# A change to a kernel

A Trainium2 kernel in raw Bass. Each change is traced through the code before it is run; then its result is given, and at the end why.

## The inputs

From the reference program:

~~~python
kernel_name = 'mk_vit_tower_d2_tok_img512_r4_e273f9'
~~~

The reference program's inputs, by name, type and shape:

~~~text
x: float32 [128, 2, 104, 104]
L0_tok_gamma: float32 [10, 104, 104]
L0_tok_beta: float32 [10, 104, 104]
L0_tok_W: float32 [128, 10, 8, 8]
L0_tok_b: float32 [128]
L0_attn_positions: float32 [256, 128]
L0_attn_scales: float32 [256]
L0_attn_values: float32 [256, 128]
L0_attn_W_out: float32 [128, 128]
L0_attn_b_out: float32 [128]
L0_ffn_weight: float32 [128, 128]
L1_ffn_router_w: float32 [64, 128]
L1_ffn_bias: float32 [64]
L1_ffn_shared_w_gate: float32 [2, 64, 128]
L1_ffn_shared_w_up: float32 [2, 64, 128]
L1_ffn_shared_w_down: float32 [2, 128, 64]
L1_ffn_w_gate: float32 [64, 64, 128]
L1_ffn_w_up: float32 [64, 64, 128]
L1_ffn_w_down: float32 [64, 128, 64]
~~~

## The kernel

This version passes the check below. Parts that the changes do not touch are left out, as marked.

~~~python
from contextlib import ExitStack
import concourse.bass as bass
from concourse import mybir
ALU = mybir.AluOpType
ACT = mybir.ActivationFunctionType
AX = mybir.AxisListType
F32 = mybir.dt.float32
BF16 = mybir.dt.bfloat16
I32 = mybir.dt.int32
RMAX = bass.bass_isa.ReduceOp.max
B, CH, S, PATCH, HP = 128, 2, 104, 8, 4
NI = S // PATCH
T = NI * NI
# ... lines 14 to 17 left out
TG = 4
# ... lines 19 to 27 left out
NE, F, TOPK = 64, 64, 6
CAP = int(N * TOPK * 2.0 / NE)
CR = -(-CAP // 128) * 128 + 128
ZR = NE * CR
# ... lines 32 to 34 left out
XW = XB + 2
NY = T * TOPK
# ... lines 37 to 41 left out
M0 = (TOPK * EARLY - NE + 1) // TG * TG
NT = -(-(TOPK * T + NE - 1) // TG) * TG
Q0, NQ = M0 // TG, NT // TG
QS = -(-(TOPK * EARLY + NE) // TG)
SUMS = QS + 10
def after(eng, sem, value):
    if not isinstance(value, int) or value > 0:
# ... lines 49 to 62 left out
def do_parts(parts, first, stop, slots, period, i, u):
    for lag, fn in parts:
        g = period * i + (u - lag)
        if not isinstance(g, int) or first <= g < stop:
            fn(g, (u - lag) % slots, (period // slots) * i + (u - lag) // slots)
def pipeline(eng, first, stop, parts, slots=2, begin=None, end=None):
    longest = max(lag for lag, _ in parts)
# ... lines 70 to 75 left out
def weave(eng, begin, end, stop, parts, slots, start, sums, sums_stop):
    period = 2 * EVERY
    longest = max(lag for lag, _ in parts)
    def do(i, u):
        s = period * i + u
        if (u - start) % EVERY == 0:
            c = (u - start) // EVERY
            if not isinstance(s, int) or start <= s < start + EVERY * sums_stop:
                do_parts(sums, 0, GSTEPS[0][1], 2, 2, i, c)
        do_parts(parts, 0, stop, slots, period, i, u)
    stretch(eng, begin, end, start + EVERY * (max(lag for lag, _ in sums) + 2),
# ... lines 87 to 89 left out
def braid(eng, begin, end, late, parts, r_first, r_stop):
    nb, period = B // 2, 6
    def do(i, u):
        third, m = (u - late) % 3, (u - late) // 3
        c = 2 * m + (third == 2)
        for kind, lag, fn in parts:
            if kind == 'b':
                g = period * i + (u - lag)
                if not isinstance(g, int) or 0 <= g < nb + (lag == 0 and fn.__name__ == "roots"):
                    fn(g, (u - lag) % 2, 3 * i + (u - lag) // 2)
            elif third != 1:
                g = 4 * i + (c - lag)
                if not isinstance(g, int) or r_first <= g < r_stop:
# ... lines 103 to 108 left out
def tiles_of(g, total=T):
    return min(TG, total - TG * g) if isinstance(g, int) else TG
def build(nc, io):
# ... lines 112 to 116 left out
    ytk = dram("ytk", (128 * NY, D))
    gbd = dram("gbd", (2, T * D))
    xed = dram("xed", (ZR + 128, XW))
# ... lines 120 to 123 left out
        def sem(name):
            return ctx.enter_context(nc.semaphore(name))
# ... lines 126 to 131 left out
        before = sb("before", [128, 128])
# ... lines 133 to 143 left out
def front(nc, io, sb0, bank, wide, c, h1d, gbd, ytk):
    used = []
    def sem(name):
        used.append(nc.alloc_semaphore(name=name))
        return used[-1]
    with ExitStack() as ctx:
# ... lines 150 to 225 left out
        with nc.Block() as block:
            @block.sync
            def _(sp):
# ... lines 229 to 248 left out
            def _(g):
# ... lines 250 to 266 left out
            def edges(v, sign, dst, link):
                at = dst
                for w0 in (0, S - HP):
                    link(v.tensor_reduce(part[:, at:at + 1], img[:, :, :, w0:w0 + HP], AX.XYZ, ALU.add))
                    at += 1
                for r0 in (0, S - HP):
                    link(v.tensor_reduce(part[:, at:at + 1], img[:, :, r0:r0 + HP, :], AX.XYZ, ALU.add))
                    at += 1
                for w0 in (0, S - HP):
                    for r0 in (0, S - HP):
                        link(v.tensor_reduce(part[:, at:at + 1], img[:, :, r0:r0 + HP, w0:w0 + HP], AX.XYZ, ALU.add))
                        at += 1
# ... lines 279 to 285 left out
            def _(v):
# ... lines 287 to 330 left out
            def _(a):
# ... lines 332 to 340 left out
            def _(pe):
# ... lines 342 to 402 left out
        with nc.Block() as block:
            @block.sync
            def _(sp):
# ... lines 406 to 412 left out
                def clear(g, slot, rnd):
                    nj = tiles_of(g)
                    sp.dma_start(ytz[:, bass.ds(TG * TOPK * D * g, nj * TOPK * D)].rearrange("p (j n) -> p j n", n=768),
# ... lines 416 to 427 left out
            def _(p):
# ... lines 429 to 447 left out
            def _(pe):
# ... lines 449 to 492 left out
            def _(a):
# ... lines 494 to 539 left out
            def _(v):
                def stats(src, dst6, dst2, nj, done6, done2, g):
# ... lines 542 to 545 left out
                    v.nop(nofuse=True)
# ... lines 547 to 587 left out
                def copy_eT(g, slot, rnd):
# ... lines 589 to 594 left out
                    else:
                        v.nop(nofuse=True).then_inc(eT_high, 1)
# ... lines 597 to 667 left out
def back(nc, io, sb0, sem, bank, wide, c, h1d, h3d, h4d, xed, ytk, out):
    ident, identb, ones, onesb = c["ident"], c["identb"], c["ones"], c["onesb"]
    before, beforeb, wq, fscale = c["before"], c["beforeb"], c["wq"], c["fscale"]
    NB = B // 2
    GR = GA
    ES = 4
# ... lines 674 to 691 left out
    xr = sb("xr", [128, 4, TG, XW])
    xrk = xr[:, :, :, :].bitcast(BF16)
# ... lines 694 to 699 left out
    it = sb("it", [NE + 1, M0])
# ... lines 701 to 732 left out
    mvd = sb_early("mvd", [128, TG, 2])
    rc = sb_early("rc", [128, TG])
    xec = sb_early("xec", [128, TG])
    hfc = sb_early("hfc", [128, TG])
    x4T = sb_early("x4T", [128, TG, D])
    lo = sb_early("lo", [128, TG, NE + 2])
    lr = sb_early("lr", [128, TG, NE + 2])
    t8 = sb_early("t8", [128, TG, 8])
    top1 = sb_early("top1", [128, 2, TG])
    slotm = sb_early("slotm", [128, TG, NE])
    valid = sb_early("valid", [128, TG, NE])
    dest = sb_early("dest", [128, TG, NE])
    dk = sb_early("dk", [128, TG, 8])
    zk = sb_early("zk", [128, TG, TOPK])
    idxs = sb_early("idxs", [128, 4, TG, TOPK], I32)
    ex = sb_early("ex", [128, TG, NE])
    zz = sb_early("zz4", [128, TG])
    s6 = sb_early("s6", [128, TG])
    den = sb_early("den", [128, TG])
    rden = sb_early("rden", [128, TG])
    th = sb_early("th", [128, TG, 2 * F])
    sa = sb_early("sa", [128, TG, 2 * F])
    hs = sb_early("hs", [128, TG, 2 * F])
    hsT = sb_early("hsT", [128, TG, D])
    early.close()
    xin = xr
    xeT = sb("xeT", [128, 2, TG, 128])
    the = sb("the", [128, 2, TG, F])
    ae = sb("ae", [128, TG, F])
    hh = sb("hh", [128, 2, TG, F])
    hT = sb("hT", [F, 2, TG, 128])
    yo = sb("yo", [128, ES, TG, D])
    gd = sb("gd", [128, ES, TG])
    idxy = sb("idxy", [128, ES, TG], I32)
    yg = sb("yg", [128, 2, TG, TOPK, D])
    h4s, ot = h3s, h4
    n = {}
    for name in ("s_wt", "s_c", "s_c2", "s_z", "s_half",
                 "bnb", "mvb_r", "xea_r", "xq_r", "q_r", "xqb_r", "qt_done", "xqT_r", "ffn_done", "h2_r", "bnc",
                 "mvc_r", "xeb_r", "sd_r", "root_r", "xn_r", "xt_done2", "xnT_r", "s_done", "e_r", "pv_done", "rzb_r", "h3_r",
                 "bnd", "mvd_r", "rsc", "x4_r", "x4t_done", "x4T_r", "lo_done", "gate_done", "up_done", "lo_r", "top_r",
                 "rep_r", "mask_r", "nl_r", "cum_done", "slot_r", "valid_r", "dest0_r", "dest_r", "taken_r",
                 "dk_r", "zk_r", "idx_r", "rank_r", "base_r", "token_r", "ex_r", "em_r", "s6_r", "den_r", "rden_r", "row_r",
                 "th_r", "sa_r", "hs_r", "hst_done", "hsT_r", "sh_done", "h4_r",
                 "first_v", "first_p", "early_v", "early_p", "late_v", "late_p", "tab_ready", "tail_z",
                 "xet_done", "xeT_r", "geu_done", "the_r", "ae_r", "hh_r", "ht_done", "hT_r", "dn_done", "gd_r", "idxy_r", "yo_r",
                 "add1_r", "add2_r", "add3_r", "ot_r"):
        n[name] = sem(name)
    h1_in = [sem(f"h1_in{i}") for i in range(2)]
# ... lines 782 to 790 stand in the diff
    pQT = bank[0][:, 0:256].bitcast(BF16)
    pF = pX = bank[1]
    pS0, pS1 = bank[2], bank[3]
    pP, rA = wide[0][:, 0:512], wide[0][:, 512:1024]
    rB, rC = wide[1][:, 0:512], wide[1][:, 512:1024]
    LATE = 7
    CUT = place_of(GSTEPS[0][1], LATE) + 1
    SPAN = [(0, CUT, LATE), (CUT, place_of(GA, LATE + 1) + 1, LATE + 1)]
    WEIGHTS = 16 * 7
    eT_ = (bank[0], bank[2])
    eG = (bank[1], bank[3])
    eH = (wide[0][:, 0:512], wide[0][:, 512:1024])
    eO = (wide[1][:, 0:512], wide[1][:, 512:1024])
    SP, PE, DVE = mybir.EngineType.SP, mybir.EngineType.PE, mybir.EngineType.DVE
    with nc.Block() as block:
        @block.gpsimd
        def _(p):
            p.memset(zrow[:, 0:XB], 0.0)
            p.memset(zrow[:, XB:XW], OUTSIDE).then_inc(n["s_c"], 1)
            p.memset(xe[:, :], 1.0).then_inc(n["s_half"], 1)
            p.memset(h1s[:, :, :, :], 0.0).then_inc(n["s_c"], 1)
            p.memset(lo[:, :, :], BIG)
            p.memset(taken[:, :], 0.0)
            p.memset(col[:, :], 0.0)
            p.iota(eiota[:, :], [[0, 2]], base=0, channel_multiplier=1)
            p.iota(tokeni[:, :], [[0, 1]], base=0, channel_multiplier=NY)
            p.iota(iiota[:, :], [[128, M0]], base=0, channel_multiplier=0).then_inc(n["s_c"], 1)
            def scatter(g, slot, rnd):
                nj = tiles_of(g)
                p.wait_ge(n["row_r"], g + 1)
                p.wait_ge(n["rank_r"], g + 1)
                p.wait_ge(n["base_r"], g + 1)
                p.wait_ge(n["idx_r"], g + 1)
# ... lines 824 to 840 stand in the diff
        def _(sp):
            def load_h1(g, slot, rnd):
                after(sp, n["h2_r"], g - 1)
                src = h1d[bass.ds(2 * g, 2), :, :].rearrange("b t d -> t b d")
                sp.dma_start(h1s[:, slot, 0:4:2, :], src[0:HALF[0]]).then_inc(h1_in[slot], 16)
                sp.dma_start(h1s[0:HALF[1], slot, 1:4:2, :], src[HALF[0]:T]).then_inc(h1_in[slot], 16)
            def store_h3(g, slot, rnd):
                sp.wait_ge(n["h3_r"], g + 1)
                dst = h3d[bass.ds(2 * T * g, 2 * T), :].rearrange("(b t) d -> t b d", t=T)
                sp.dma_start(dst[0:HALF[0]], h3[:, slot, 0:4:2, :]).then_inc(h3_out[slot], 16)
                sp.dma_start(dst[HALF[0]:T], h3[0:HALF[1], slot, 1:4:2, :]).then_inc(h3_out[slot], 16)
            sp.wait_ge(n["s_c"], 3)
            sp.dma_start(wgu[:, :, :], io["wgu"]).then_inc(n["s_wt"], 16)
            sp.dma_start(wdt[:, :, :], io["wdt"]).then_inc(n["s_wt"], 16)
            sp.dma_start(rbias[:, :], io["rbias"].rearrange("o e -> (o e)").partition_broadcast(128)).then_inc(n["s_wt"], 16)
            for dst, src in ((rwt, "rwt"), (sgu, "sgu"), (sdt, "sdt")):
                sp.dma_start(dst[:, :], io[src]).then_inc(n["s_wt"], 16)
            sp.dma_start(xed[ZR:ZR + 128, :], zrow[:, :]).then_inc(n["s_wt"], 16)
            def load_h3(g, slot, rnd):
                nj = tiles_of(g)
                last = 3 * (slot // 2) + 2 + slot % 2
                for p in range(2):
                    stored = 3 * rnd + (last - p) // 2 + 1
                    sp.wait_ge(h3_out[p], 32 * (min(stored, NB // 2) if isinstance(stored, int) else stored))
                after(sp, n["h4_r"], g - 3)
                sp.dma_start(h3s[:, slot, 0:nj, :],
                             h3d[bass.ds(TG * 128 * g, nj * 128), :].rearrange("(j p) d -> p j d", p=128))\
                    .then_inc(h3_in[slot], 16)
            def store_h4(g, slot, rnd):
                nj = tiles_of(g)
                sp.wait_ge(n["h4_r"], g + 1)
                sp.dma_start(h4d[bass.ds(TG * 128 * g, nj * 128), :].rearrange("(j p) d -> p j d", p=128),
                             h4[:, slot, 0:nj, :]).then_inc(h4_out[slot], 16)
            braid(sp, 0, place_of(GR + 2, LATE - 1) + 1, LATE - 1,
                  [('b', 0, load_h1), ('b', 3, store_h3), ('r', 3, halves(store_h4)), ('r', 0, load_h3)], 0, GR)
            def load_rows(q, slot, rnd):
                rows = entries(SP, tin, TG * q, TG, ZR)
                after(sp, n["xet_done"], q - ES + 1)
                after(sp, n["idxy_r"], q - ES + 1)
                for j, row in enumerate(rows):
                    sp.dma_start(xin[:, slot, j, :], xed[bass.ds(row, 128), :]).then_inc(xin_in[slot], 16)
            def load_y(g, slot, rnd):
                nj = tiles_of(g)
                after(sp, n["ot_r"], g - 1)
                sp.dma_start(yg[:, slot, 0:nj, :, :],
                             ytk[:, :].rearrange("(p t k) d -> p t k d", p=128, k=TOPK)[:, bass.ds(TG * g, nj), :, :])\
                    .then_inc(yg_in[slot], 16)
                sp.dma_start(h4s[:, slot, 0:nj, :],
                             h4d[bass.ds(TG * 128 * g, nj * 128), :].rearrange("(j p) d -> p j d", p=128))\
                    .then_inc(h4_in[slot], 16)
            def store_out(g, slot, rnd):
                nj = tiles_of(g)
                sp.wait_ge(n["ot_r"], g + 1)
                sp.dma_start(out[bass.ds(TG * 128 * g, nj * 128), :].rearrange("(j p) d -> p j d", p=128),
# ... lines 895 to 904 stand in the diff
            pipeline(sp, 0, NQ, rows, ES, end=2 * ES)
            for e in range(0, NE, 4):
                for row in entries(SP, ttail, e, 4, ZR - 128):
                    sp.dma_start(xed[bass.ds(row, 128), :], zrow[:, :]).then_inc(n["tail_z"], 16)
            pipeline(sp, 0, NQ, rows, ES, begin=2 * ES, end=Q0)
            sp.wait_ge(n["tail_z"], 16 * NE)
            pipeline(sp, 0, NQ, rows, ES, begin=Q0, end=SUMS)
            spread_up_to(QS)
            sp.wait_ge(h4_out[0], 16 * (-(-GR // 2)))
            sp.wait_ge(h4_out[1], 16 * (GR // 2))
            move_sums = [(0, load_y), (2, store_out)]
            weave(sp, SUMS, NQ, NQ, rows, ES, SUMS, move_sums, NS)
            spread_up_to(NQ)
            pipeline(sp, 0, GR, move_sums, begin=NS)
            sp.wait_ge(ot_out[0], 16 * (-(-GR // 2)))
            sp.wait_ge(ot_out[1], 16 * (GR // 2))
        @block.tensor
        def _(pe):
            pe.wait_ge(n["s_wt"], WEIGHTS)
            pe.wait_ge(n["s_c"], 3)
            def turn_q(g, slot, rnd):
                pe.wait_ge(n["xqb_r"], g + 1)
                after(pe, n["xqT_r"], g)
                for j in range(4):
                    last = pe.transpose(pQT[:, j * D:(j + 1) * D], xqb[:, j, :], identb[:, :])
                last.then_inc(n["qt_done"], 1)
            def ffn(g, slot, rnd):
                pe.wait_ge(n["xqT_r"], g + 1)
                after(pe, n["xnT_r"], g)
                for j in range(4):
                    last = pe.matmul(pF[:, j * D:(j + 1) * D], xqT[:, j, :], wq[:, :], start=True, stop=True)
                last.then_inc(n["ffn_done"], 1)
            def turn_x(g, slot, rnd):
                pe.wait_ge(n["xn_r"], g + 1)
                after(pe, n["xnT_r"], g)
                for i in range(2):
                    for h, m in enumerate(HALF):
                        last = pe.transpose(pX[:, 256 * i + 128 * h:256 * i + 128 * h + m],
                                            xn[0:m, slot, 2 * i + h, :], ident[0:m, 0:m])
                last.then_inc(n["xt_done2"], 1)
            def scores(g, slot, rnd):
                pe.wait_ge(n["xnT_r"], g + 1)
                after(pe, n["e_r"], 2 * g)
                for i in range(2):
                    for h, m in enumerate(HALF):
                        dst = (pS0, pS1)[h][0:m, 256 * i:256 * i + T]
                        last = pe.matmul(dst, xnT[:, i, 128 * h:128 * h + m], xnT[:, i, 0:T], start=True, stop=True)
                last.then_inc(n["s_done"], 1)
            def mix(g, slot, rnd):
# ... lines 954 to 962 left out
            def turn_r(g, slot, rnd):
                pe.wait_ge(n["x4_r"], g + 1)
                after(pe, n["h4_r"], g)
                for j in range(tiles_of(g)):
                    last = pe.transpose(rA[:, j * 128:(j + 1) * 128], xr[:, slot, j, 0:D], ident[:, :])
# ... lines 968 to 1015 left out
            def up(q, slot, rnd):
# ... lines 1017 to 1019 left out
                pe.nop(nofuse=True)
# ... lines 1021 to 1024 left out
            def turn_hh(q, slot, rnd):
                pe.wait_ge(n["hh_r"], q + 1)
                after(pe, n["hT_r"], q - 1)
                pe.nop(nofuse=True)
# ... lines 1029 to 1031 left out
            def down(q, slot, rnd):
# ... lines 1033 to 1035 left out
                pe.nop(nofuse=True)
# ... lines 1037 to 1081 left out
            pipeline(pe, 0, NQ, [(0, turn_e), (1, up), (3, down), (2, turn_hh)], ES)
        @block.scalar
        def _(a):
# ... lines 1085 to 1097 left out
                after(a, n["rzb_r"], g - 1)
                for h, (e, ps, m) in enumerate(((e0, pS0, HALF[0]), (e1, pS1, HALF[1]))):
                    for i in range(2):
                        last = a.activation(e[0:m, i, 0:T], ps[0:m, 256 * i:256 * i + T], ACT.Exp, scale=SCALE,
                                            accum_out=zsum[0:m, slot, 2 * i + h:2 * i + h + 1])
                    last.then_inc(n["e_r"], 1)
            def roots(s_, slot, rnd):
                if not isinstance(s_, int) or s_ < NB:
                    a.wait_ge(n["xea_r"], s_ + 1)
                after(a, n["xeb_r"], s_)
                after(a, n["root_r"], s_)
                a.activation(sd[:, :], xe[:, :], ACT.Sqrt, bias=c["eps_ln"][:, :]).then_inc(n["sd_r"], 1)
            a.wait_ge(n["s_half"], 3)
            def copy_x4(g, slot, rnd):
                nj = tiles_of(g)
                a.wait_ge(n["x4t_done"], g + 1)
                after(a, n["up_done"], g)
                a.activation(x4T[:, 0:nj, :].rearrange("p j d -> p (j d)"), rA[:, 0:nj * 128], ACT.Copy)\
                    .then_inc(n["x4T_r"], 1)
            def tanh(g, slot, rnd):
                nj = tiles_of(g)
                a.wait_ge(n["gate_done"], g + 1)
                after(a, n["sa_r"], g)
                a.activation(th[:, 0:nj, :], rC[:, 0:nj * 128].rearrange("p (j f) -> p j f", j=nj),
                             ACT.Tanh, scale=0.5).then_inc(n["th_r"], 1)
            def probs(g, slot, rnd):
                a.wait_ge(n["nl_r"], g + 1)
                after(a, n["den_r"], g)
                for j in range(tiles_of(g)):
                    last = a.activation(ex[:, j, :], lo[:, j, 0:NE], ACT.Exp, bias=top1[:, slot % 2, j:j + 1],
                                        accum_out=zz[:, j:j + 1])
                last.then_inc(n["ex_r"], 1)
            def copy_h(g, slot, rnd):
                nj = tiles_of(g)
                a.wait_ge(n["hst_done"], g + 1)
                after(a, n["sh_done"], g)
                a.activation(hsT[:, 0:nj, :].rearrange("p j d -> p (j d)"), rA[:, 0:nj * 128], ACT.Copy)\
                    .then_inc(n["hsT_r"], 1)
            def copy_xe(q, slot, rnd):
                a.wait_ge(n["xet_done"], q + 1)
                after(a, n["geu_done"], q - 1)
                a.activation(xeT[:, slot % 2, :, :].rearrange("p j d -> p (j d)"), eT_[slot % 2][:, :], ACT.Copy)\
                    .then_inc(n["xeT_r"], 1)
            def tanh_e(q, slot, rnd):
                a.wait_ge(n["geu_done"], q + 1)
                after(a, n["ae_r"], q - 1)
                a.activation(the[:, slot % 2, :, :], eG[slot % 2][:, :].rearrange("p (j f) -> p j f", j=TG)[:, :, 0:F],
                             ACT.Tanh, scale=0.5).then_inc(n["the_r"], 1)
            def copy_y(q, slot, rnd):
# ... lines 1147 to 1153 stand in the diff
                last.then_inc(n["yo_r"], 1)
            for span, (s0, s1) in zip(SPAN, GSTEPS):
                braid(a, *span, [('r', 1, halves(tanh)), ('b', 0, roots), ('r', 1, probs), ('b', 1, copy_x), ('b', 1, expo),
                                 ('b', 0, copy_q), ('r', 1, halves(copy_h)), ('r', 0, halves(copy_x4))], s0, s1)
            pipeline(a, 0, NQ, [(0, copy_xe), (1, tanh_e), (3, copy_y)], ES)
        @block.vector
        def _(v):
            v.wait_ge(n["s_wt"], WEIGHTS)
            v.tensor_scalar(wdt[:, :, :], wdt[:, :, :], 0.5, None, ALU.mult).then_inc(n["s_half"], 1)
            v.tensor_scalar(sdt[:, :], sdt[:, :], 0.25, None, ALU.mult).then_inc(n["s_half"], 1)
            v.wait_ge(n["s_c"], 3)
            def stats(src, dst6, dst2, nj, done6, done2, g):
                for j in range(nj):
                    last = v.bn_stats(dst6[:, j, :], src[:, j, :])
                last.then_inc(n[done6], 1)
                v.wait_ge(n[done6], g + 1)
                v.nop(nofuse=True)
                for j in range(nj):
                    last = v.bn_aggr(dst2[:, j, :], dst6[:, j, :])
                last.then_inc(n[done2], 1)
                v.wait_ge(n[done2], g + 1)
            def stats_q(g, slot, rnd):
                v.wait_ge(h1_in[slot], 32 * (rnd + 1))
                stats(h1s[:, slot, :, :], bstb, mvb, 4, "bnb", "mvb_r", g)
                v.tensor_scalar(xe[:, 4:8], mvb[:, :, 1], 0.0, None, ALU.add).then_inc(n["xea_r"], 1)
            def roots(s_, slot, rnd):
                v.wait_ge(n["sd_r"], s_ + 1)
                v.reciprocal(root[:, :], sd[:, :]).then_inc(n["root_r"], 1)
                v.wait_ge(n["root_r"], s_ + 1)
            def quant(g, slot, rnd):
                after(v, n["xqb_r"], g)
                for j in range(4):
                    last = v.tensor_scalar(xq[:, j, :], h1s[:, slot, j, :], mvb[:, j, 0:1], ra[:, j:j + 1],
                                           ALU.subtract, ALU.mult)
                last.then_inc(n["xq_r"], 1)
                v.wait_ge(n["xq_r"], g + 1)
                v.tensor_scalar(xq[:, :, :], xq[:, :, :], fscale[:, 0:1], FP8_MAX, ALU.mult, ALU.min).then_inc(n["q_r"], 1)
                v.wait_ge(n["q_r"], 4 * g + 1)
                v.tensor_scalar(qmag[:, :, :].bitcast(I32), xq[:, :, :].bitcast(I32), 0x7F800000, None,
                                ALU.bitwise_and).then_inc(n["q_r"], 1)
                v.wait_ge(n["q_r"], 4 * g + 2)
                v.tensor_scalar(qmag[:, :, :], qmag[:, :, :], MINEXP, ROUND, ALU.max, ALU.mult).then_inc(n["q_r"], 1)
                v.wait_ge(n["q_r"], 4 * g + 3)
                v.scalar_tensor_tensor(xq[:, :, :], xq[:, :, :], -FP8_MAX, qmag[:, :, :], ALU.max, ALU.add)\
                    .then_inc(n["q_r"], 1)
                v.wait_ge(n["q_r"], 4 * g + 4)
                after(v, n["qt_done"], g)
                v.tensor_tensor(xqb[:, :, :], xq[:, :, :], qmag[:, :, :], ALU.subtract).then_inc(n["xqb_r"], 1)
            def ffn_out(g, slot, rnd):
                v.wait_ge(n["ffn_done"], g + 1)
                after(v, n["h3_r"], g - 1)
                after(v, n["xn_r"], g)
                v.scalar_tensor_tensor(h2[:, slot, :, :], pF[:, :].rearrange("p (j d) -> p j d", j=4),
                                       fscale[:, 1:2], h1s[:, slot, :, :], ALU.mult, ALU.add).then_inc(n["h2_r"], 1)
                v.wait_ge(n["h2_r"], g + 1)
                stats(h2[:, slot, :, :], bstc, mvc, 4, "bnc", "mvc_r", g)
                v.tensor_scalar(xe[:, 0:4], mvc[:, :, 1], 0.0, None, ALU.add).then_inc(n["xeb_r"], 1)
            def norm_x(g, slot, rnd):
                after(v, n["pv_done"], g - 1)
                for j in range(4):
                    last = v.tensor_scalar(xn[:, slot, j, :], h2[:, slot, j, :], mvc[:, j, 0:1], rb[:, j:j + 1],
                                           ALU.subtract, ALU.mult)
                last.then_inc(n["xn_r"], 1)
            def attn_out(g, slot, rnd):
                v.wait_ge(n["pv_done"], g + 1)
                if not isinstance(g, int) or g >= 2:
                    v.wait_ge(h3_out[slot], 32 * rnd)
                for h, m in enumerate(HALF):
                    last = v.reciprocal(rzb[0:m, h:4:2], zsum[0:m, slot, h:4:2])
                last.then_inc(n["rzb_r"], 1)
                v.wait_ge(n["rzb_r"], g + 1)
                for i in range(2):
                    for h, m in enumerate(HALF):
                        j = 2 * i + h
                        last = v.scalar_tensor_tensor(h3[0:m, slot, j, :], pP[0:m, 256 * i + D * h:256 * i + D * h + D],
                                                      rzb[0:m, j:j + 1], h2[0:m, slot, j, :], ALU.mult, ALU.add)
                last.then_inc(n["h3_r"], 1)
            def norm(g, slot, rnd):
                nj = tiles_of(g)
                v.wait_ge(h3_in[slot], 16 * (rnd + 1))
                after(v, n["x4_r"], g)
                stats(h3s[:, slot, :, :], bstd, mvd, nj, "bnd", "mvd_r", g)
                rsqrt(v, mvd[:, 0:nj, 1], LN_EPS, rc[:, 0:nj], xec[:, 0:nj], hfc[:, 0:nj], n["rsc"], RSQRT_STEPS * g)
                scattered(g, slot, rnd)
                for j in range(nj):
                    last = v.tensor_scalar(xr[:, slot, j, 0:D], h3s[:, slot, j, :], mvd[:, j, 0:1], rc[:, j:j + 1],
                                           ALU.subtract, ALU.mult)
# ... lines 1241 to 1247 stand in the diff
                after(v, n["ex_r"], g)
                v.tensor_tensor(lo[:, 0:nj, 0:NE], rB[:, 0:nj * NE].rearrange("p (j e) -> p j e", j=nj),
                                rbias[:, :].unsqueeze(1).to_broadcast([128, nj, NE]), ALU.add).then_inc(n["lo_r"], 1)
                v.wait_ge(n["lo_r"], g + 1)
                v.nop(nofuse=True)
                for j in range(nj):
                    last = v.max(t8[:, j, :], lo[:, j, :])
                last.then_inc(n["top_r"], 1)
                v.wait_ge(n["top_r"], g + 1)
                v.tensor_scalar(top1[:, slot % 2, 0:nj], t8[:, 0:nj, 2], -1.0, None, ALU.mult).then_inc(n["nl_r"], 1)
                for j in range(nj):
                    last = v.match_replace(lr[:, j, :], t8[:, j, :], lo[:, j, :], -BIG)
                last.then_inc(n["rep_r"], 1)
                v.wait_ge(n["rep_r"], g + 1)
                v.tensor_scalar(mask[:, 0:nj, :], lr[:, 0:nj, 0:NE], -BIG / 2, None, ALU.is_le).then_inc(n["mask_r"], 1)
            def silu_gate(g, slot, rnd):
                nj = tiles_of(g)
                v.wait_ge(n["th_r"], g + 1)
                after(v, n["hs_r"], g)
                v.scalar_tensor_tensor(sa[:, 0:nj, :], th[:, 0:nj, :], 1.0,
                                       rC[:, 0:nj * 128].rearrange("p (j f) -> p j f", j=nj), ALU.add, ALU.mult)\
                    .then_inc(n["sa_r"], 1)
            def silu_up(g, slot, rnd):
                nj = tiles_of(g)
                v.wait_ge(n["up_done"], g + 1)
                after(v, n["hst_done"], g)
                v.tensor_tensor(hs[:, 0:nj, :], sa[:, 0:nj, :], rC[:, 0:nj * 128].rearrange("p (j f) -> p j f", j=nj),
                                ALU.mult).then_inc(n["hs_r"], 1)
            def place(g, slot, rnd):
                nj = tiles_of(g)
                v.wait_ge(n["cum_done"], g + 1)
                after(v, n["taken_r"], g)
                v.tensor_tensor(slotm[:, 0:nj, :], rB[:, 256:256 + nj * NE].rearrange("p (j e) -> p j e", j=nj),
                                taken[:, :].unsqueeze(1).to_broadcast([128, nj, NE]), ALU.add).then_inc(n["slot_r"], 1)
                v.wait_ge(n["slot_r"], g + 1)
                v.tensor_tensor(taken[:, :], taken[:, :], rB[:, 0:NE], ALU.add).then_inc(n["taken_r"], 1)
                v.scalar_tensor_tensor(valid[:, 0:nj, :], slotm[:, 0:nj, :], float(CAP), mask[:, 0:nj, :],
                                       ALU.is_lt, ALU.mult).then_inc(n["valid_r"], 1)
                v.tensor_tensor(dest[:, 0:nj, :], slotm[:, 0:nj, :],
                                first1[:, :].unsqueeze(1).to_broadcast([128, nj, NE]), ALU.add).then_inc(n["dest0_r"], 1)
                v.wait_ge(n["dest0_r"], g + 1)
                v.wait_ge(n["valid_r"], g + 1)
                v.tensor_tensor(dest[:, 0:nj, :], dest[:, 0:nj, :], valid[:, 0:nj, :], ALU.mult).then_inc(n["dest_r"], 1)
                v.wait_ge(n["dest_r"], g + 1)
                v.nop(nofuse=True)
                for j in range(nj):
                    last = v.max(dk[:, j, :], dest[:, j, :])
                last.then_inc(n["dk_r"], 1)
                v.wait_ge(n["dk_r"], g + 1)
                v.tensor_scalar(zk[:, 0:nj, :], dk[:, 0:nj, 0:TOPK], 0.0, float(ZR + 1), ALU.is_equal, ALU.mult)\
                    .then_inc(n["zk_r"], 1)
                v.wait_ge(n["zk_r"], g + 1)
                v.scalar_tensor_tensor(idxs[:, slot, 0:nj, :], dk[:, 0:nj, 0:TOPK], -1.0, zk[:, 0:nj, :],
                                       ALU.add, ALU.add).then_inc(n["idx_r"], 1)
            def denominator(g, slot, rnd):
# ... lines 1303 to 1312 left out
                for j in range(nj):
                    last = v.tensor_tensor_scan(xrk[:, slot, j, 2 * XK:2 * XB], onesb[:, 0:NE], mask[:, j, :],
                                                float(TOPK * j - 1), ALU.mult, ALU.add)
                last.then_inc(n["rank_r"], 1)
                v.tensor_scalar(xr[:, slot, 0:nj, XB:XW], token[:, 0:1].unsqueeze(1).to_broadcast([128, nj, 2]), 0.0, None,
                                ALU.add).then_inc(n["base_r"], 1)
                v.wait_ge(n["base_r"], g + 1)
                v.tensor_scalar(token[:, :], token[:, :], float(TG * TOPK), None, ALU.add).then_inc(n["token_r"], 1)
                v.wait_ge(n["rden_r"], g + 1)
                v.tensor_tensor(xr[:, slot, 0:nj, XG:XK], lr[:, 0:nj, 0:NE],
                                rden[:, 0:nj].unsqueeze(2).to_broadcast([128, nj, NE]), ALU.mult).then_inc(n["row_r"], 1)
            def shared_out(g, slot, rnd):
# ... lines 1325 to 1327 left out
                if not isinstance(g, int) or g >= 2:
# ... lines 1329 to 1345 left out
            link(v.memset(col[C:C + 1, 8:9], float(ZR)))
            link(v.memset(col[C:C + 1, 4:5], float(ZR)))
# ... lines 1348 to 1360 left out
            def counted(groups, ready, done):
                v.wait_ge(n["taken_r"], groups)
                v.wait_ge(n["h4_r"], groups)
                v.nop(nofuse=True).then_inc(n[ready], 1)
                v.wait_ge(n[done], 1)
                link(v.tensor_scalar(col[0:C, 7:8], rB[0:C, 0:1], float(CAP), None, ALU.min))
            def tables_early():
# ... lines 1368 to 1379 left out
                for step, dst in ((3, texp), (4, tin)):
                    v.wait_ge(n["early_p"], step)
                    for i, w in enumerate(range(0, M0, 512)):
                        m = min(512, M0 - w)
                        link(v.tensor_copy(dst[:, w:w + m], (rA, rC)[i][0:1, 0:m]))
                    v.nop(nofuse=True).then_inc(n["early_v"], 1)
                v.nop(nofuse=True).then_inc(n["tab_ready"], 1)
            def tables_late():
                m = NT - M0
                link(v.tensor_copy(it[:, 0:m], iiota[:, 0:m]))
                link(v.tensor_scalar(it[:, 0:m], it[:, 0:m], 128.0 * M0, None, ALU.add))
                counted(GR, "late_v", "late_p")
                link(v.tensor_tensor(col[0:C, 13:14], col[0:C, 5:6], col[0:C, 7:8], ALU.add))
                link(v.tensor_scalar(coli[:, 0:1], col[0:C, 7:8], 127.0, None, ALU.add))
                link(v.tensor_scalar(coli[:, 1:2], coli[:, 0:1], 7, None, ALU.logical_shift_right))
                link(v.tensor_copy(col[0:C, 9:10], coli[:, 1:2]))
                link(v.tensor_tensor(col[0:C, 10:11], col[0:C, 9:10], col[0:C, 1:2], ALU.is_gt))
                link(v.tensor_tensor(col[0:C, 11:12], col[0:C, 9:10], col[0:C, 1:2], ALU.subtract))
                link(v.tensor_tensor(col[0:C, 11:12], col[0:C, 11:12], col[0:C, 10:11], ALU.subtract))
                link(v.tensor_scalar(col[0:C, 16:17], col[0:C, 1:2], 128.0, None, ALU.mult))
                link(v.tensor_scalar(col[0:C, 17:19], col[0:C, 10:12], 128.0, None, ALU.mult))
                v.nop(nofuse=True).then_inc(n["late_v"], 1)
                v.wait_ge(n["late_p"], 2)
                link(v.tensor_copy(col[:, 20:23], rB[0:C + 1, 128:131]))
                link(v.tensor_copy(col[:, 24:27], rB[0:C + 1, 132:135]))
                link(v.tensor_scalar(col[:, 24:25], col[:, 24:25], 128.0 * M0, None, ALU.max))
                link(v.tensor_tensor(col[:, 25:26], col[:, 24:25], col[:, 25:26], ALU.add))
                link(v.tensor_tensor(col[:, 21:23], col[:, 21:23], col[:, 24:26], ALU.add))
                link(v.tensor_tensor(col[:, 28:31], col[:, 20:23], col[:, 16:19], ALU.add))
                link(v.tensor_tensor(col[0:C, 2:3], col[0:C, 5:6], col[0:C, 20:21], ALU.subtract))
                link(v.tensor_tensor(col[0:C, 6:7], col[0:C, 5:6], col[0:C, 16:17], ALU.add))
                link(v.tensor_tensor(col[0:C, 3:4], col[0:C, 6:7], col[0:C, 21:22], ALU.subtract))
                link(v.tensor_tensor(col[0:C, 6:7], col[0:C, 6:7], col[0:C, 17:18], ALU.add))
                link(v.tensor_tensor(col[0:C, 4:5], col[0:C, 6:7], col[0:C, 22:23], ALU.subtract))
                for part in range(3):
                    if part:
                        v.wait_ge(n["late_p"], 2 + part)
                    rows_of(m, col[:, 20 + part:21 + part], col[:, 28 + part:29 + part], col[:, 2 + part:3 + part],
                            part == 2).then_inc(n["late_v"], 1)
                    v.wait_ge(n["late_v"], 3 + part)
                v.wait_ge(n["late_p"], 5)
                link(v.tensor_copy(texp[:, M0:NT], rA[0:1, 0:m]))
                link(v.tensor_copy(tin[:, M0:NT], rC[0:1, 0:m]))
                link(v.tensor_copy(ttail[:, :], rB[0:1, 192:192 + NE]))
                v.nop(nofuse=True).then_inc(n["tab_ready"], 1)
            def pick(q, slot, rnd):
                experts = entries(DVE, texp, TG * q, TG, NE - 1)
                v.wait_ge(xin_in[slot], 64 * (rnd + 1))
                after(v, n["yo_r"], q - ES + 1)
                v.nop(nofuse=True)
                for j, e in enumerate(experts):
# ... lines 1431 to 1437 stand in the diff
                last.then_inc(n["idxy_r"], 1)
            def act_e(q, slot, rnd):
                half = slot % 2
                gu = eG[half][:, :].rearrange("p (j f) -> p j f", j=TG)
                v.wait_ge(n["the_r"], q + 1)
                after(v, n["hh_r"], q)
                v.scalar_tensor_tensor(ae[:, :, :], the[:, half, :, :], 1.0, gu[:, :, 0:F], ALU.add, ALU.mult)\
                    .then_inc(n["ae_r"], 1)
                v.wait_ge(n["ae_r"], q + 1)
                after(v, n["ht_done"], q - 1)
                v.tensor_tensor(hh[:, half, :, :], ae[:, :, :], gu[:, :, F:2 * F], ALU.mult).then_inc(n["hh_r"], 1)
            def copy_hT(q, slot, rnd):
                v.wait_ge(n["ht_done"], q + 1)
                after(v, n["dn_done"], q - 1)
                v.tensor_copy(hT[:, slot % 2, :, :].rearrange("p j d -> p (j d)"), eH[slot % 2][0:F, :])\
                    .then_inc(n["hT_r"], 1)
            for k, (a, b) in enumerate(GSTEPS):
                braid(v, *SPAN[k], [('b', 1, ffn_out), ('b', 0, stats_q), ('r', 1, choose), ('r', 1, halves(silu_gate)),
                                    ('b', 2, attn_out), ('r', 1, place), ('b', 0, roots), ('b', 1, norm_x),
                                    ('b', 0, quant), ('r', 1, halves(silu_up)), ('r', 1, denominator), ('r', 0, norm),
                                    ('r', 1, shared_out)], a, b)
                (tables_early, tables_late)[k]()
            def add_up(g, slot, rnd):
                nj = tiles_of(g)
                y = yg[:, slot, 0:nj, :, :]
                v.wait_ge(yg_in[slot], 16 * (rnd + 1))
                v.tensor_tensor(y[:, :, 0:3, :], y[:, :, 0:3, :], y[:, :, 3:6, :], ALU.add).then_inc(n["add1_r"], 1)
                v.wait_ge(n["add1_r"], g + 1)
                v.tensor_tensor(y[:, :, 0, :], y[:, :, 0, :], y[:, :, 1, :], ALU.add).then_inc(n["add2_r"], 1)
                v.wait_ge(h4_in[slot], 16 * (rnd + 1))
                v.tensor_tensor(y[:, :, 2, :], y[:, :, 2, :], h4s[:, slot, 0:nj, :], ALU.add).then_inc(n["add3_r"], 1)
                v.wait_ge(n["add2_r"], g + 1)
                v.wait_ge(n["add3_r"], g + 1)
                if not isinstance(g, int) or g >= 2:
                    v.wait_ge(ot_out[slot], 16 * rnd)
                v.tensor_tensor(ot[:, slot, 0:nj, :], y[:, :, 0, :], y[:, :, 2, :], ALU.add).then_inc(n["ot_r"], 1)
            hidden = [(1, act_e), (2, copy_hT), (0, pick)]
            pipeline(v, 0, NQ, hidden, ES, end=SUMS - 1)
            weave(v, SUMS - 1, NQ + 2, NQ, hidden, ES, SUMS - 1, [(0, add_up)], NS)
            pipeline(v, 0, GR, [(0, add_up)], begin=NS)
def lay_out(a):
    import numpy as np
    x = np.ascontiguousarray(a["x"])
    padded = np.zeros((B, CH, S + 2 * HP, S + 2 * HP), x.dtype)
    padded[:, :, HP:HP + S, HP:HP + S] = x
    own = x.reshape(B, CH, NI, PATCH, NI, PATCH).transpose(2, 4, 1, 3, 5, 0).reshape(NI, NI, K, B)
    off = padded.reshape(B, CH, NI + 1, PATCH, NI + 1, PATCH).transpose(2, 4, 1, 3, 5, 0).reshape(NI + 1, NI + 1, K, B)
    col = np.stack([own, off[1:, :NI], off[1:, 1:], off[:NI, :NI], off[:NI, 1:]], axis=2)
    col = col.reshape(T, NCTX, K, B).transpose(2, 0, 1, 3)
# ... lines 1487 to 1525 left out
~~~

## The check

Each version is built for the chip and then run in the instruction-level simulator with its race detector on. The run must end, and the outputs must be finite and agree with the reference within bounds. A version can fail by a data race, a semaphore race, a deadlock, NaN or inf, wrong values, a read of memory that it has not written, or a refusal by the build. The simulator fills memory that was never written with NaN and refuses most reads of bytes that still belong to an earlier tile.

## Change 1, to the kernel above

~~~diff
--- before.py
+++ after.py
@@ -782,9 +782,10 @@
     h3_out = [sem(f"h3_out{i}") for i in range(2)]
     h3_in = [sem(f"h3_in{i}") for i in range(4)]
     h4_out = [sem(f"h4_out{i}") for i in range(2)]
-    scat = [sem(f"scat{i}") for i in range(4)]
+    scat = [[sem(f"scat{i}_{m}") for m in range(2)] for i in range(4)]
+    HALFG = TOPK * TG // 2
     xin_in = [sem(f"xin_in{i}") for i in range(ES)]
-    yo_out = [sem(f"yo_out{i}") for i in range(ES)]
+    yo_out = [[sem(f"yo_out{i}_{m}") for m in range(2)] for i in range(ES)]
     yg_in = [sem(f"yg_in{i}") for i in range(2)]
     h4_in = [sem(f"h4_in{i}") for i in range(2)]
     ot_out = [sem(f"ot_out{i}") for i in range(2)]
@@ -824,17 +825,30 @@
                 p.nop(nofuse=True)
                 for j in range(nj):
                     for k in range(TOPK):
+                        at = (TOPK * j + k) // 2
+                        if at > 0:
+                            p.wait_ge(scat[slot][k % 2], 16 * (HALFG * rnd + at))
+                            p.nop(nofuse=True)
+                        elif not isinstance(g, int) or g > 0:
+                            p.wait_ge(scat[(slot - 1) % 4][k % 2], 16 * HALFG * (rnd + (1 if slot else 0)))
+                            p.nop(nofuse=True)
                         p.indirect_dma_start(
                             xed[:, :], bass.IndirectOffsetOnAxis(ap=idxs[:, slot, j, k:k + 1], axis=0),
-                            xr[:, slot, j, :], None, bounds_check=ZR - 1, oob_is_err=False).then_inc(scat[slot], 16)
+                            xr[:, slot, j, :], None, bounds_check=ZR - 1, oob_is_err=False).then_inc(scat[slot][k % 2], 16)
             def spread(q, slot, rnd):
                 p.wait_ge(n["idxy_r"], q + 1)
                 p.wait_ge(n["yo_r"], q + 1)
                 p.nop(nofuse=True)
                 for j in range(TG):
+                    if j >= 2:
+                        p.wait_ge(yo_out[slot][j % 2], 16 * (TG // 2 * rnd + 1))
+                        p.nop(nofuse=True)
+                    elif not isinstance(q, int) or q > 0:
+                        p.wait_ge(yo_out[(slot - 1) % ES][j % 2], 16 * (TG // 2 * (rnd + (1 if slot else 0))))
+                        p.nop(nofuse=True)
                     p.indirect_dma_start(
                         ytk[:, :], bass.IndirectOffsetOnAxis(ap=idxy[:, slot, j:j + 1], axis=0),
-                        yo[:, slot, j, :], None, bounds_check=128 * NY - 1, oob_is_err=False).then_inc(yo_out[slot], 16)
+                        yo[:, slot, j, :], None, bounds_check=128 * NY - 1, oob_is_err=False).then_inc(yo_out[slot][j % 2], 16)
             pipeline(p, 0, GR, [(0, scatter)], 4)
             pipeline(p, 0, NQ, [(0, spread)], ES)
         @block.sync
@@ -895,10 +909,12 @@
                              ot[:, slot, 0:nj, :]).then_inc(ot_out[slot], 16)
             def scattered_up_to(groups):
                 for k in range(4):
-                    sp.wait_ge(scat[k], 16 * TOPK * sum(tiles_of(g) for g in range(k, groups, 4)))
+                    for m in range(2):
+                        sp.wait_ge(scat[k][m], 16 * TOPK // 2 * sum(tiles_of(g) for g in range(k, groups, 4)))
             def spread_up_to(stop):
                 for k in range(ES):
-                    sp.wait_ge(yo_out[k], 16 * TG * len(range(k, stop, ES)))
+                    for m in range(2):
+                        sp.wait_ge(yo_out[k][m], 16 * TG // 2 * len(range(k, stop, ES)))
             sp.wait_ge(n["tab_ready"], 2)
             scattered_up_to(GR)
             rows = [(0, load_rows)]
@@ -1147,7 +1163,8 @@
                 a.wait_ge(n["dn_done"], q + 1)
                 a.wait_ge(n["gd_r"], q + 1)
                 if not isinstance(q, int) or q >= ES:
-                    a.wait_ge(yo_out[slot], 16 * TG * rnd)
+                    for m in range(2):
+                        a.wait_ge(yo_out[slot][m], 16 * TG // 2 * rnd)
                 for j in range(TG):
                     last = a.activation(yo[:, slot, j, :], eO[slot % 2][:, j * D:(j + 1) * D], ACT.Copy,
                                         scale=gd[:, slot, j:j + 1])
@@ -1241,7 +1258,8 @@
                 last.then_inc(n["x4_r"], 1)
             def scattered(g, slot, rnd):
                 if not isinstance(g, int) or g >= 4:
-                    v.wait_ge(scat[slot], 16 * TOPK * TG * rnd)
+                    for m in range(2):
+                        v.wait_ge(scat[slot][m], 16 * HALFG * rnd)
             def choose(g, slot, rnd):
                 nj = tiles_of(g)
                 v.wait_ge(n["lo_done"], g + 1)
@@ -1431,7 +1449,8 @@
                     last = v.tensor_copy(gd[:, slot, j:j + 1], xin[:, slot, j, bass.ds(e + XG, 1)])
                 last.then_inc(n["gd_r"], 1)
                 if not isinstance(q, int) or q >= ES:
-                    v.wait_ge(yo_out[slot], 16 * TG * rnd)
+                    for m in range(2):
+                        v.wait_ge(yo_out[slot][m], 16 * TG // 2 * rnd)
                 for j, e in enumerate(experts):
                     last = v.tensor_tensor(idxy[:, slot, j:j + 1], xrk[:, slot, j, bass.ds(e + 2 * XK, 1)],
                                            xin[:, slot, j, XB:XB + 1], ALU.add)
~~~

### Trace

1. Hunks in order.
   - Allocation: `scat` and `yo_out` become 4×2 semaphore lists. `HALFG = TOPK * TG // 2` is new.
   - `scatter`: a wait and a nop go before each indirect DMA into `xed`, and increments go to `scat[slot][k % 2]`.
   - `spread`: the same before each indirect DMA into `ytk`, with `yo_out[slot][j % 2]`.
   - `scattered_up_to`, `spread_up_to` (sync): two waits per slot at half the count.
   - `copy_y` (scalar): two waits of `16 * TG // 2 * rnd`.
   - `scattered` (vector): two waits of `16 * HALFG * rnd`.
   - `pick` (vector): two waits as in `copy_y`.
   No tile, bank or shape changes.

2. Constants. `NI = 104 // 8 = 13`, so `T = 169`. With `TG = 4` the row groups come to 43, taking `GA` (its line is left out) as the ceiling. Groups 0 to 41 hold four tiles, and `tiles_of(42) = 169 - 168 = 1`. `TOPK = 6` makes `HALFG = 12`. `NT` is 1014 + 63 = 1077 rounded up to 1080, so `NQ = 270`.

3. Does the parity split put equal halves in the two semaphores? The DMA number inside a group is `6j + k`, and 6j is even, so `k % 2` is its parity. A full group gives 12 increments of 16 to each. Each single tile gives three to each. The split is even, including in group 42.

4. First trip of `scatter`: g=0, slot 0, rnd 0. For j=0, k=0 and k=1, `at = 0` and `g > 0` is false, so two DMAs go out unwaited, one per semaphore. For k=2, `at = 1` and the wait is `scat[0][0] >= 16`, where one increment was issued before. For k=3 the same on `scat[0][1]`. For j=3, k=5, `at = 23 // 2 = 11` and the wait is 176, with exactly eleven earlier odd DMAs. Every wait asks for everything already issued to that semaphore, so it is reachable.

5. Group turnover. g=1, slot 1, rnd 0: the wait is `scat[0][k % 2] >= 16 * 12 * (0 + 1)` = 192, the full total of group 0. g=4, slot 0, rnd 1: `(0 - 1) % 4 = 3`, value 16·12·1 = 192, the total of group 3. Then `at = 1` waits `scat[0][0] >= 16 * (12 + 1)` = 208, met by group 0's 192 and group 4's first even DMA. Middle trip g=22: slot 2, rnd 5 waits `scat[1]` at 192·6 = 1152; groups 1, 5, 9, 13, 17, 21 are six. The formula tracks the previous group for both slot cases.

6. Last trip g=42: slot 2, rnd 10. The opening wait is on `scat[1]` at 192·11 = 2112; groups 1 to 41 in steps of four are eleven. The inner waits are `16 * (120 + at)` with at 1 and 2; groups 2 to 38 are ten full rounds, 120 per parity. The partial group is the last, so no later formula assumes that it gave 12.

7. Could a shared semaphore be met by the wrong increments? The Trainium skill's DMA page says that two DMAs in flight on one semaphore can fill a count before the earlier one has landed. Here each new DMA on a parity waits for the whole count of that semaphore, and the first of a group waits for the previous group's same-parity total. At most one DMA per semaphore is in flight, and two overall. This is tighter than the old code, where up to 24 shared one semaphore.

8. `spread`, q=0: j=0 and 1 go out unwaited. j=2 waits `yo_out[0][0] >= 16 * (2 * 0 + 1)`; `TG // 2 * rnd + 1` groups as (2·rnd)+1. j=3 waits for the odd one. q=1 waits `yo_out[0][m] >= 32`. q=4, slot 0, rnd 1: `yo_out[3]` at 16·2·1 = 32, the total of q=3. q=269: slot 1, rnd 67 waits `yo_out[0]` at 16·2·68 = 2176; slot 0 holds q = 0 to 268, 68 groups. All counts match.

9. Loops with a symbolic g take the `elif` branch unconditionally. If such a trip covered g=0, slot 0 rnd 0 gives a wait for zero, which passes. The slot is an integer, as `(u - lag) % slots` shows, so both list indices are plain; only `rnd` enters the value, as in existing waits.

10. Can Pool block for ever? The new waits name only DMAs that Pool issued earlier, and these need no further instruction of Pool or another engine once issued. The opening waits (`row_r`, `rank_r`, `base_r`, `idx_r`, `yo_r`, `idxy_r`) remain. Every `spread` follows every `scatter` in program order as before. No new cross-engine cycle arises.

11. Sync side. `16 * TOPK // 2 * sum` is 48 per tile. For k=2 there are 41 tiles: 1968, equal to 16·(120+3) from step 6. `spread_up_to(270)` for slot 0 gives 32·68 = 2176, and for slot 2, 32·67. Both halves are waited, so `xed` and `ytk` reads stay behind the same scatters and spreads as before.

12. Reuse of sources. `norm` calls `scattered` before writing `xr[:, slot, ...]`: at g=4, both halves at 192, hence all 24 DMAs that read slot 0. `copy_y` at q=4 waits both halves at 32, all four DMAs that read `yo[:, 0]`; `pick` does so before rewriting `idxy`. The even half alone would leave a hazard, but `for m in range(2)` covers both.

13. Semaphores: the printed list `n` holds 91 names and the back lists held 28, now 36: 127. The Trainium skill gives 256 per core. Semaphores of the front and the outer build are left out; the growth is eight. The names `scat{i}_{m}` and `yo_out{i}_{m}` do not collide with printed ones. `HALFG` is defined in `back` before the blocks that close over it.

14. Remaining users: every printed use of `scat` or `yo_out` was rewritten. Left-out lines could hold another and cannot be judged. The nops after the waits follow the existing `p.nop(nofuse=True)` form and touch no memory.

15. Weighing: no fault was found. The riskiest place is the source reuse of `xr` and `yo` behind split counters, closed by `v.wait_ge(scat[slot][m], 16 * HALFG * rnd)` and its twin in `copy_y`. The change only throttles DMAs and keeps every consumer's total, so a pass is expected.

Verdict before the run: it passes the check (chance of passing: 92 in 100).

### Result

The version passed the check. It also gave the right result on a Trainium2 chip.

## Why change 1 passed

A near version failed with a semaphore race:

~~~text
SemaphoreRace: Pool (I-2319) waits for semaphore $201 scat0 >= 16, which can be met by Pool (I-2314) (incremented it to 16) and also by Pool (I-2317) (incremented it to 32): on hardware the wait may pass after either.
~~~

From that version to this one (the hunks that bear on the fault; 4 others are left out):

~~~diff
--- before.py
+++ after.py
@@ -783,7 +783,8 @@
     h3_in = [sem(f"h3_in{i}") for i in range(4)]
     h4_out = [sem(f"h4_out{i}") for i in range(2)]
-    scat = [sem(f"scat{i}") for i in range(4)]
+    scat = [[sem(f"scat{i}_{m}") for m in range(2)] for i in range(4)]
+    HALFG = TOPK * TG // 2
     xin_in = [sem(f"xin_in{i}") for i in range(ES)]
-    yo_out = [sem(f"yo_out{i}") for i in range(ES)]
+    yo_out = [[sem(f"yo_out{i}_{m}") for m in range(2)] for i in range(ES)]
     yg_in = [sem(f"yg_in{i}") for i in range(2)]
     h4_in = [sem(f"h4_in{i}") for i in range(2)]
@@ -825,14 +826,14 @@
                 for j in range(nj):
                     for k in range(TOPK):
-                        at = TOPK * j + k
-                        if at >= 2:
-                            p.wait_ge(scat[slot], 16 * (TOPK * TG * rnd + at - 1))
+                        at = (TOPK * j + k) // 2
+                        if at > 0:
+                            p.wait_ge(scat[slot][k % 2], 16 * (HALFG * rnd + at))
                             p.nop(nofuse=True)
                         elif not isinstance(g, int) or g > 0:
-                            p.wait_ge(scat[(slot - 1) % 4], 16 * (TOPK * TG * (rnd + (1 if slot else 0)) + at - 1))
+                            p.wait_ge(scat[(slot - 1) % 4][k % 2], 16 * HALFG * (rnd + (1 if slot else 0)))
                             p.nop(nofuse=True)
                         p.indirect_dma_start(
                             xed[:, :], bass.IndirectOffsetOnAxis(ap=idxs[:, slot, j, k:k + 1], axis=0),
-                            xr[:, slot, j, :], None, bounds_check=ZR - 1, oob_is_err=False).then_inc(scat[slot], 16)
+                            xr[:, slot, j, :], None, bounds_check=ZR - 1, oob_is_err=False).then_inc(scat[slot][k % 2], 16)
             def spread(q, slot, rnd):
                 p.wait_ge(n["idxy_r"], q + 1)
@@ -841,12 +842,12 @@
                 for j in range(TG):
                     if j >= 2:
-                        p.wait_ge(yo_out[slot], 16 * (TG * rnd + j - 1))
+                        p.wait_ge(yo_out[slot][j % 2], 16 * (TG // 2 * rnd + 1))
                         p.nop(nofuse=True)
                     elif not isinstance(q, int) or q > 0:
-                        p.wait_ge(yo_out[(slot - 1) % ES], 16 * (TG * (rnd + (1 if slot else 0)) + j - 1))
+                        p.wait_ge(yo_out[(slot - 1) % ES][j % 2], 16 * (TG // 2 * (rnd + (1 if slot else 0))))
                         p.nop(nofuse=True)
                     p.indirect_dma_start(
                         ytk[:, :], bass.IndirectOffsetOnAxis(ap=idxy[:, slot, j:j + 1], axis=0),
-                        yo[:, slot, j, :], None, bounds_check=128 * NY - 1, oob_is_err=False).then_inc(yo_out[slot], 16)
+                        yo[:, slot, j, :], None, bounds_check=128 * NY - 1, oob_is_err=False).then_inc(yo_out[slot][j % 2], 16)
             pipeline(p, 0, GR, [(0, scatter)], 4)
             pipeline(p, 0, NQ, [(0, spread)], ES)
~~~

The place most easily broken is the throttle inside `scatter` and `spread`, where Pool waits on counts raised by its own unfinished DMAs. The near version kept one semaphore per slot and waited for all but the latest DMA: `p.wait_ge(scat[slot], 16 * (TOPK * TG * rnd + at - 1))`. At g=0, `at = 2`, that is 16 with two DMAs out. The message names exactly this: `scat0 >= 16` "can be met by Pool (I-2314) ... and also by Pool (I-2317)". The DMA skill page gives the same reason: with two DMAs in flight on one semaphore, a partial count does not say whose data landed.

Here `.then_inc(scat[slot][k % 2], 16)` separates neighbours, and `p.wait_ge(scat[slot][k % 2], 16 * (HALFG * rnd + at))` asks for everything issued earlier on that parity. Counts: `at = 1` waits 16 after one even DMA; `at = 11` waits 176 after eleven. At a group's start the wait is the previous group's whole parity total, 192 for g=1. So one DMA per semaphore is in flight, and only one increment can reach each value.

`spread` does the same by `j % 2`; its old `j - 1` wait had the same shape and would likely have raced too (the message names only `scat0`).

The near version was not run on a chip.

The trace in hindsight. The forecast was right. Step 7 decided it: "At most one DMA per semaphore is in flight, and two overall", supported by the counts of steps 4 to 6 and 8. Recounted, those hold: 192 at g=1, 1152 at g=22, 2112 at g=42, 2176 at q=269, and 127 printed semaphores in `back`. Step 2 took the 43 groups from a left-out line for `GA`; step 13 left front and outer semaphores uncounted; step 14 could not exclude left-out users of `scat` or `yo_out`. The simulator pass settles these for the check: the build accepted the semaphores and no stale user broke it. The chip run separately gave the right result.

To carry over. When a change lets a queue wait on its own unfinished DMAs, check that every wait asks for all increments issued so far on that semaphore, except those ordered after the increments that it counts; an "all but the last" count on one shared semaphore can be met by either DMA when nothing orders the last one after the others.
